# A change to a kernel

A Trainium2 kernel in raw Bass. Each change is traced through the code before it is run; then its result is given, and at the end why.

## The inputs

From the reference program:

~~~python
kernel_name = 'mk_adj_preln_d2_adj_512_130db9'
_drawn_inputs = setup_inputs
def setup_inputs(seed: int = 0):
    np.random.seed(seed)
    _w = jnp.asarray
    def _rec_inputs():
        import jax
        import jax.numpy as jnp
        _gk = jax.random.key(seed)
        x = 7.22e-05 + 1 * jax.random.normal(jax.random.fold_in(_gk, 1), (64, 256, 512), jnp.float32)
        _a = jax.random.bernoulli(jax.random.fold_in(_gk, 2), 0.125, (64, 256, 256))
        _a = jnp.logical_or(_a, jnp.swapaxes(_a, -1, -2))
        _a = jnp.logical_or(_a, jnp.eye(256, dtype=bool))
        _af = _a.astype(jnp.float32)
        _af = _af * jax.random.uniform(jax.random.fold_in(_gk, 3), (64, 256, 256), jnp.float32, 0.05, 1)
        adj = _af
        return x, adj
    x, adj = _rec_inputs()
    def _L0_gnn_setup():
        import jax, jax.numpy as jnp
        import numpy as np
        B, N, D = (8, 2048, 512)
        key = jax.random.key(seed)
        ks = jax.random.split(key, 8)
        scale = 0.5 / np.sqrt(D)
        x = jax.random.normal(ks[0], (B, N, D), dtype=jnp.float32)
        adj = jax.random.uniform(ks[1], (B, N, N), dtype=jnp.float32)
        Wq_w = jax.random.normal(ks[2], (D, D), dtype=jnp.float32) * scale
        Wk_w = jax.random.normal(ks[3], (D, D), dtype=jnp.float32) * scale
        Wv_w = jax.random.normal(ks[4], (D, D), dtype=jnp.float32) * scale
        Wq_b = jnp.zeros((D,), dtype=jnp.float32)
        Wk_b = jnp.zeros((D,), dtype=jnp.float32)
        Wv_b = jnp.zeros((D,), dtype=jnp.float32)
        return {'x': x, 'adj': adj, 'Wq_w': Wq_w, 'Wq_b': Wq_b, 'Wk_w': Wk_w, 'Wk_b': Wk_b, 'Wv_w': Wv_w, 'Wv_b': Wv_b}
    _L0_gnn_all = _L0_gnn_setup()
    _L0_gnn_in = {k: v for k, v in _L0_gnn_all.items() if k in ('Wq_w', 'Wq_b', 'Wk_w', 'Wk_b', 'Wv_w', 'Wv_b', )}
    del _L0_gnn_all
    def _L1_gnn_setup():
        import jax, jax.numpy as jnp
        import numpy as np
        EPS = 1e-06
        key = jax.random.key(seed)
        k1, k2, k3 = jax.random.split(key, 3)
        B, N, F, O = (8, 4096, 512, 512)
        x = jax.random.normal(k1, (B, N, F), dtype=jnp.float32)
        adj = jax.random.uniform(k2, (B, N, N), dtype=jnp.float32)
        W = jax.random.normal(k3, (O, 2 * F), dtype=jnp.float32) * (1.0 / np.sqrt(2 * F))
        return {'x': x, 'adj': adj, 'W': W}
    _L1_gnn_all = _L1_gnn_setup()
    _L1_gnn_in = {k: v for k, v in _L1_gnn_all.items() if k in ('W', )}
    del _L1_gnn_all
    return {
        "x": x,
        "adj": adj,
        "L0_gnn_Wq_w": _L0_gnn_in["Wq_w"],
        "L0_gnn_Wq_b": _L0_gnn_in["Wq_b"],
        "L0_gnn_Wk_w": _L0_gnn_in["Wk_w"],
        "L0_gnn_Wk_b": _L0_gnn_in["Wk_b"],
        "L0_gnn_Wv_w": _L0_gnn_in["Wv_w"],
        "L0_gnn_Wv_b": _L0_gnn_in["Wv_b"],
        "L1_gnn_W": _L1_gnn_in["W"],
    }
def setup_inputs(seed=0):
    import zlib
    import numpy as np
    out = dict(_drawn_inputs(seed))
    spreads = {'L0_gnn_Wq_b': (0.0, 0.1), 'L0_gnn_Wk_b': (0.0, 0.1), 'L0_gnn_Wv_b': (0.0, 0.1)}
    factors = {}
    for name, (base, spread) in spreads.items():
        noise = np.random.default_rng([zlib.crc32(name.encode()), seed]).standard_normal(out[name].shape)
        drawn = base * np.exp(spread * noise) if base else spread * noise
        out[name] = jnp.asarray(drawn.astype(out[name].dtype))
    for name, factor in factors.items():
        out[name] = (out[name] * factor).astype(out[name].dtype)
    return out
~~~

## The kernel

This version passes the check below. Parts that the changes do not touch are left out, as marked.

~~~python
from contextlib import ExitStack
import concourse.bass as bass
from concourse import mybir
F32 = mybir.dt.float32
F32R = mybir.dt.float32r
I32 = mybir.dt.int32
ALU = mybir.AluOpType
ACT = mybir.ActivationFunctionType
AX_X = mybir.AxisListType.X
P = 128
LN_EPS = 1e-5
DEG_EPS = 1e-6
Q = 32
A11, A12, S1, S3, S2, A22, S4 = range(1, 8)
B11, B21, T3, T1, T2, T4, B22 = range(1, 8)
PRODUCTS = (A11, A12, S1, S2, S3, A22, S4)
WEIGHTS = (B11, B21, T1, T2, T3, T4, B22)
ROUNDS = 2
# ... lines 19 to 25 stand in the diff
    return ROUNDS * p + r + 1
def gnn_layers(nc, x, x_t, adj, adj_t, wq, bq, wk, bk, wv_t, bv, w1_t, out):
    graphs, nodes, dim = x.shape
    G = 2
    PAIRS = graphs // G
    NT = nodes // P
    T = G * NT
    DT = dim // P
# ... lines 34 to 41 left out
    t_d = nc.dram_tensor("t_store", (2, P, DT, dim), F32, kind="Internal").ap()
    with ExitStack() as ctx:
        def sb(name, shape, dt=F32):
            return ctx.enter_context(nc.sbuf_tensor(name, shape, dt))
        def sem(name):
            return ctx.enter_context(nc.semaphore(name))
        n_h, n_l = sb("n_h", [P, DT, dim], F32R), sb("n_l", [P, DT, dim], F32R)
        wv_h, wv_l = sb("wv_h", [P, DT, dim], F32R), sb("wv_l", [P, DT, dim], F32R)
        mix_h = {m: sb(f"mix{m}_h", [P, 2, dim], F32R) for m in (B11, B21, T3, T4, B22)}
        mix_l = {m: sb(f"mix{m}_l", [P, 2, dim], F32R) for m in (B11, B21, T3, T4, B22)}
        mix_h[T1], mix_l[T1] = n_h[:, 0:2, :], n_l[:, 0:2, :]
        mix_h[T2], mix_l[T2] = n_h[:, 2:4, :], n_l[:, 2:4, :]
# ... lines 54 to 59 stand in the diff
                  S1: hT_h[:, 0, :], S2: hT_h[:, 1, :], S3: hT_h[:, 2, :], A22: hT_h[:, 3, :]}
        part_l = {A11: g_l[:, 0, :], A12: g_l[:, 1, :], S4: g_l[:, 0, :],
                  S1: hT_l[:, 0, :], S2: hT_l[:, 1, :], S3: hT_l[:, 2, :], A22: hT_l[:, 3, :]}
        kz_h, kz_l = sb("kz_h", [P, 4, 512], F32R), sb("kz_l", [P, 4, 512], F32R)
        v_h, v_l = sb("v_h", [P, T, dim], F32R), sb("v_l", [P, T, dim], F32R)
        w_h, w_l = sb("w_h", [P, G, NT, nodes], F32R), sb("w_l", [P, G, NT, nodes], F32R)
        at_h, at_l = sb("at_h", [P, T, nodes], F32R), sb("at_l", [P, T, nodes], F32R)
        x_in = sb("x_in", [P, T, dim])
        xb = sb("xb", [P, T, dim])
        x1 = sb("x1", [P, T, dim])
# ... lines 70 to 84 stand in the diff
        at_w = tuple(a[:, :, :].rearrange("p t n -> p (t n)").rearrange("p (k o) -> p k o", o=dim) for a in (at_h, at_l))
        ident = sb("ident", [P, P])
        diagonal = sb("diagonal", [P, P], I32)
        ones = sb("ones", [P, 2], F32R)
        minus_half = sb("minus_half", [P, NT])
# ... lines 90 to 102 left out
        sums, sum_inv = sb("sums", [P, T]), sb("sum_inv", [P, T])
        bank = [ctx.enter_context(nc.psum_tensor(f"bank{b}", [P, 512], F32)) for b in range(8)]
# ... lines 105 to 107 left out
        consts, ident_zero, ident_done = sem("consts"), sem("ident_zero"), sem("ident_done")
        diagonal_done = sem("diagonal_done")
        parts_done, setup_psum = sem("parts_done"), sem("setup_psum")
        n_high, n_split = sem("n_high"), sem("n_split")
        n_stored, n_loaded = sem("n_stored"), sem("n_loaded")
        t_stored, t_loaded = sem("t_stored"), sem("t_loaded")
        u_done, bias_columns_done = sem("u_done"), sem("bias_columns_done")
        wv_high, wv_split = sem("wv_high"), sem("wv_split")
        mixed, mix_high, mix_split = sem("mixed"), sem("mix_high"), sem("mix_split")
        b22_high, b22_split = sem("b22_high"), sem("b22_split")
        x_loaded, adj_loaded, adjT_loaded = sem("x_loaded"), sem("adj_loaded"), sem("adjT_loaded")
        h_turned, g_turned = sem("h_turned"), sem("g_turned")
        h_stored, g_stored = [sem(f"h_stored{g}") for g in range(G)], [sem(f"g_stored{g}") for g in range(G)]
        h_moved, g_moved = [sem(f"h_moved{g}") for g in range(G)], [sem(f"g_moved{g}") for g in range(G)]
# ... lines 122 to 127 left out
        h_done = [sem(f"h_done{n}") for n in range(2)]
        key_bias_done, xb_done = sem("key_bias_done"), sem("xb_done")
        deg_done = sem("deg_done")
        first_psum, first_high, first_split = sem("first_psum"), sem("first_high"), sem("first_split")
        hT_high, hT_split = sem("hT_high"), sem("hT_split")
        combined, part_high, part_split = sem("combined"), sem("part_high"), sem("part_split")
        at_high, at_split = sem("at_high"), sem("at_split")
        kp_psum, kp_high, kp_split = sem("kp_psum"), sem("kp_high"), sem("kp_split")
        v_psum, v_high, v_split = sem("v_psum"), sem("v_high"), sem("v_split")
        p_psum, z_summed = sem("p_psum"), sem("z_summed")
        p0_copied, u2_copied, u3_copied = sem("p0_copied"), sem("u2_copied"), sem("u3_copied")
        ha1_done, ha0_done = sem("ha1_done"), sem("ha0_done")
# ... lines 140 to 145 stand in the diff
        def steps(engine, first_step, step, last_step, final_step):
            first_step()
# ... lines 148 to 152 left out
        def is_first(i):
            return isinstance(i, int) and i == 1
# ... lines 155 to 169 left out
        def split_w(engine, i, g):
            engine.wait_ge(w_high, G * i + g + 1)
            engine.tensor_tensor(w_l[:, g], w[:, g], w_h[:, g].bitcast(F32), ALU.subtract).then_inc(w_split, 1)
        block = ctx.enter_context(nc.Block())
        @block.sync
        def _(sp):
            def load_x(i):
                sp.dma_start(x_in[:, :, :], x_d[i]).then_inc(x_loaded, 16)
            def load_adjT(i):
                sp.dma_start(adjT[:, :, :], adjT_d[i]).then_inc(adjT_loaded, 16)
# ... lines 180 to 199 stand in the diff
                sp.dma_start(t_d[1, :, 2 * k:2 * k + 2, :], at_w[1].bitcast(F32)).then_inc(t_stored, 16)
            def load_t(k):
                half = slice(2 * k, 2 * k + 2)
                sp.dma_start(n_h[:, half, :].bitcast(F32), t_d[0, :, half, :]).then_inc(t_loaded, 16)
                sp.dma_start(n_l[:, half, :].bitcast(F32), t_d[1, :, half, :]).then_inc(t_loaded, 16)
            def load_n(j, p):
                half = slice(2 * (p - 2), 2 * (p - 1))
                sp.wait_ge(p_psum, PER_PAIR * j + products_done(p, 1))
                sp.dma_start(n_h[:, half, :].bitcast(F32), n_d[0, :, half, :]).then_inc(n_loaded, 16)
                sp.dma_start(n_l[:, half, :].bitcast(F32), n_d[1, :, half, :]).then_inc(n_loaded, 16)
            def load_adj(i):
                sp.wait_ge(w_split, G * (i + 1))
                sp.dma_start(adj_in, adj_d[i]).then_inc(adj_loaded, 16)
            def store_out(j, src):
# ... lines 214 to 225 left out
            sp.dma_start(bv_b[:, :], bv.rearrange("(a d) -> a d", a=1).to_broadcast([P, dim])).then_inc(bv_loaded, 16)
# ... lines 227 to 233 left out
            sp.dma_start(x1[:, :, :], w1_t[0:dim].rearrange("(t p) o -> p t o", p=P)).then_inc(wh_loaded, 16)
            sp.wait_ge(xb_done, T)
            load_x(1)
            def first_step():
                store_blocks(0, 0, h_turned, NT, h_stored)
                store_t(0, T1)
                sp.wait_ge(h_stored[0], 16)
                load_turned(0, 0, h_moved)
                store_blocks(0, 1, h_turned, T, h_stored)
                sp.wait_ge(h_stored[1], 16)
# ... lines 244 to 247 left out
                sp.dma_start(n_d[0], n_h[:, :, :].bitcast(F32)).then_inc(n_stored, 16)
                sp.dma_start(n_d[1], n_l[:, :, :].bitcast(F32)).then_inc(n_stored, 16)
                sp.wait_ge(at_split, 1)
# ... lines 251 to 269 stand in the diff
                load_adjT(i + 1)
# ... lines 271 to 277 stand in the diff
                store_out(i - 1, x_in)
            steps(sp, first_step, step, last_step, final_step)
# ... lines 280 to 282 left out
        def _(pool):
# ... lines 284 to 290 left out
            pool.tensor_scalar(diagonal[:, :], ident[:, :], -1.0, None, ALU.mult).then_inc(diagonal_done, 1)
            def scale_and_shift(n, i, g):
                tiles = slice(NT * g, NT * g + NT)
                pool.wait_ge(moments_done[n], 2 * (G * i + g + 1))
# ... lines 295 to 310 left out
            def low_part(j, m):
                pool.wait_ge(part_high, 7 * j + m)
                pool.tensor_tensor(part_blocks(part_l[m]), part_source(j, m), part_blocks(part_h[m]).bitcast(F32),
                                   ALU.subtract).then_inc(part_split, 1)
# ... lines 315 to 359 left out
            def step(i):
# ... lines 361 to 363 left out
                scale_and_shift(0, i + 1, 0)
# ... lines 365 to 374 stand in the diff
                low_at(i)
# ... lines 376 to 398 left out
        def _(pe):
            def product(dst, terms, start=True, stop=True, more=False):
                for n, (lh, ll, rh, rl) in enumerate(terms):
# ... lines 402 to 404 left out
                    mm = pe.matmul(dst, ll, rh, start=False, stop=last, skip_group_check=more)
                return mm
            def turn_first(dt):
# ... lines 408 to 411 left out
                for t in range(T):
                    mm = pe.transpose(bank[TR_BANK + dt % 2][:, t * P:(t + 1) * P], h[:, t, dt * P:(dt + 1) * P], ident[:, :])
                mm.then_inc(first_psum, 1)
            for o in range(DT):
                pe.wait_ge(wqk_loaded[o], 32)
                for t in range(DT):
                    mm = pe.matmul(bank[t][:, :], xb[:, o, t * P:(t + 1) * P], x1[:, o, :],
# ... lines 419 to 427 left out
            pe.matmul(bank[5][:, :], ones_f, wb_parts[:, 0, :], start=True, stop=True).then_inc(setup_psum, 1)
# ... lines 429 to 432 left out
            pe.matmul(bank[4][:, DT:DT + 1], ones_f, sums[:, 0:1], start=True, stop=True).then_inc(setup_psum, 1)
            pe.wait_ge(n_split, DT)
            def kp(i, dt):
                cols = slice(dt * P, (dt + 1) * P)
                product(bank[KP_BANK[dt]][:, :],
                        [(n_h[:, c, cols], n_l[:, c, cols], hT_h[:, c, :], hT_l[:, c, :]) for c in range(DT)]
                        ).then_inc(kp_psum, 1)
# ... lines 440 to 444 left out
            def all_kp(i):
                pe.wait_ge(hT_split, T * i)
# ... lines 447 to 457 stand in the diff
                for kt in range(NT):
                    keys = slice(g * nodes + kt * P, g * nodes + (kt + 1) * P)
                    dst = bank[SCORE_BANK[g]][:, kt * nodes:(kt + 1) * nodes]
# ... lines 461 to 467 left out
                    else:
                        mm = product(dst, terms)
                mm.then_inc(score_psum, 1)
            def v(i, t):
                if t >= 2:
                    pe.wait_ge(exp_done, NT * (G * i + t - 1))
                rows = slice(t * P, (t + 1) * P)
                product(bank[V_BANK[t]][:, :], [(hT_h[:, c, rows], hT_l[:, c, rows], wv_h[:, c, :], wv_l[:, c, :])
# ... lines 476 to 488 stand in the diff
                if qt == 0:
                    pe.wait_ge(v_split, T * i + NT * (g + 1))
                    pe.wait_ge(w_split, G * i + g + 1)
                cols = slice(qt * P, (qt + 1) * P)
# ... lines 493 to 495 left out
            def strassen(j, p, r):
                part, weight = PRODUCTS[p], WEIGHTS[p]
                dst = {0: X_BANK, 1: Y_BANK, 2: Z_BANK, 3: X_BANK, 4: X_BANK, 5: X_BANK, 6: Z_BANK}[p][r]
                rows = [slice(c * ROUNDS * P + r * P, c * ROUNDS * P + (r + 1) * P) for c in range(2)]
                product(bank[dst][:, :],
                        [(part_h[part][:, rows[c]], part_l[part][:, rows[c]], mix_h[weight][:, c, :], mix_l[weight][:, c, :])
                         for c in range(2)], start=p < 3, more=p in (3, 4, 5, 6)).then_inc(p_psum, 1)
# ... lines 503 to 533 left out
            def step(i):
                j = i - 1
                layer0(i)
                pe.wait_ge(part_split, 7 * j + A11)
# ... lines 538 to 542 left out
                pe.wait_ge(part_split, 7 * j + A12)
                strassen(j, 1, 0)
                strassen(j, 1, 1)
                pe.wait_ge(part_split, 7 * j + S1)
                pe.wait_ge(t_loaded, 64 * j + 32)
                pe.wait_ge(v_split, T * i + 2)
                strassen(j, 2, 0)
                strassen(j, 2, 1)
                pe.wait_ge(part_split, 7 * j + S2)
                pe.wait_ge(t_loaded, 64 * (j + 1))
                pe.wait_ge(p0_copied, ROUNDS * j + 1)
                strassen(j, 3, 0)
                pe.wait_ge(p0_copied, ROUNDS * j + 2)
                strassen(j, 3, 1)
                pe.wait_ge(at_split, j + 1)
                pe.wait_ge(z_split, T * j + NT)
                pe.wait_ge(v_split, T * (i + 1))
                az(j, 0, AZ_BANK[0])
                pe.wait_ge(u2_copied, ROUNDS * j + 1)
                strassen(j, 4, 0)
# ... lines 563 to 568 stand in the diff
                pe.wait_ge(u3_copied, ROUNDS * j + 1)
                strassen(j, 5, 0)
                pe.wait_ge(u3_copied, ROUNDS * j + 2)
                strassen(j, 5, 1)
                pe.wait_ge(part_split, 7 * j + S4)
                pe.wait_ge(ha1_done, ROUNDS * j + 1)
                strassen(j, 6, 0)
                pe.wait_ge(ha1_done, ROUNDS * j + 2)
                strassen(j, 6, 1)
# ... lines 578 to 586 stand in the diff
                pe.wait_ge(y_done, T * j + 2)
                av(i, 2, AV_BANK[2])
                pe.wait_ge(y_done, T * j + 3)
                av(i, 3, AV_BANK[3])
            def last_step(i):
# ... lines 592 to 597 left out
                pe.wait_ge(part_split, 7 * j + A11)
                strassen(j, 0, 0)
                strassen(j, 0, 1)
                pe.wait_ge(part_split, 7 * j + A12)
                pe.wait_ge(x1_done, T * i + 1)
                strassen(j, 1, 0)
                pe.wait_ge(sum_inv_done, i + 1)
                strassen(j, 1, 1)
                pe.wait_ge(part_split, 7 * j + S1)
                pe.wait_ge(t_loaded, 64 * j + 32)
                pe.wait_ge(x1_done, T * i + 3)
                strassen(j, 2, 0)
                strassen(j, 2, 1)
                pe.wait_ge(part_split, 7 * j + S2)
                pe.wait_ge(t_loaded, 64 * (j + 1))
                pe.wait_ge(p0_copied, ROUNDS * j + 1)
                strassen(j, 3, 0)
                pe.wait_ge(p0_copied, ROUNDS * j + 2)
                strassen(j, 3, 1)
                pe.wait_ge(at_split, j + 1)
                pe.wait_ge(z_split, T * j + NT)
                pe.wait_ge(x1_done, T * (i + 1))
                az(j, 0, LAST_AZ_BANK[0])
                pe.wait_ge(u2_copied, ROUNDS * j + 1)
                strassen(j, 4, 0)
                pe.wait_ge(u2_copied, ROUNDS * j + 2)
                strassen(j, 4, 1)
                az(j, 1, LAST_AZ_BANK[1])
                pe.wait_ge(part_split, 7 * j + A22)
                pe.wait_ge(u3_copied, ROUNDS * j + 1)
                strassen(j, 5, 0)
                pe.wait_ge(u3_copied, ROUNDS * j + 2)
                strassen(j, 5, 1)
                pe.wait_ge(part_split, 7 * j + S4)
                pe.wait_ge(ha1_done, ROUNDS * j + 1)
                strassen(j, 6, 0)
                pe.wait_ge(ha1_done, ROUNDS * j + 2)
# ... lines 635 to 681 left out
        def _(act):
# ... lines 683 to 694 left out
            def high_mix(m):
                dst = at_w[0] if m in (T1, T2) else mix_h[m][:, :, :]
# ... lines 697 to 707 left out
            def high_kp(i, dt):
                act.wait_ge(kp_psum, DT * i + dt + 1)
                nc.scalar.activation(kz_h[:, dt, :], bank[KP_BANK[dt]][:, :], ACT.Identity,
                                     bias=kp_bias[:, dt:dt + 1]).then_inc(kp_high, 1)
            def exp(i, g):
                act.wait_ge(score_psum, G * i + g + 1)
# ... lines 714 to 716 left out
            def high_v(i, t):
                high(v_h[:, t, :], bank[V_BANK[t]][:, :], v_psum, T * i + t + 1, v_high)
            def high_w(i, g):
                act.wait_ge(w_done, G * i + g + 1)
                nc.scalar.activation(w_h[:, g], w[:, g], ACT.Copy).then_inc(w_high, 1)
# ... lines 722 to 728 stand in the diff
                nc.scalar.activation(ha1[r], bank[X_BANK[r]][:, :], ACT.Copy).then_inc(u3_copied, 1)
            def copy_u2(j, r):
                act.wait_ge(p_psum, PER_PAIR * j + products_done(3, r))
                nc.scalar.activation(u2[r], bank[X_BANK[r]][:, :], ACT.Copy).then_inc(u2_copied, 1)
            def high_z(j, t):
                g, r = divmod(t, NT)
                if g == 0:
                    high(kz_h[:, t, :], z_sum[r], z_summed, ROUNDS * j + r + 1, z_high)
                else:
                    high(kz_h[:, t, :], bank[X_BANK[r]][:, :], p_psum, PER_PAIR * j + products_done(5, r), z_high)
# ... lines 739 to 774 left out
            def layer0(i):
# ... lines 776 to 795 left out
                act.wait_ge(g_moved[0], 64 * (j + 1))
# ... lines 797 to 800 left out
            def step(i):
                j = i - 1
                layer0(i)
                act.wait_ge(g_turned, T * (j + 1))
# ... lines 805 to 809 left out
                act.wait_ge(combined, 4 * j + 1)
                high_part(j, S1)
                act.wait_ge(combined, 4 * j + 2)
# ... lines 813 to 832 stand in the diff
                high_z(j, 2)
                high_z(j, 3)
                act.wait_ge(p_psum, PER_PAIR * j + products_done(5, 1))
# ... lines 836 to 840 left out
            def last_step(i):
# ... lines 842 to 844 left out
                act.wait_ge(z_split, T * j)
                high_v(i, 2)
                high_v(i, 3)
                act.wait_ge(combined, 4 * j + 1)
                high_part(j, S1)
                act.wait_ge(combined, 4 * j + 2)
                high_part(j, S3)
                act.wait_ge(combined, 4 * j + 3)
                high_part(j, S2)
# ... lines 854 to 865 stand in the diff
                copy_u2(j, 1)
                act.wait_ge(w_split, G * (i + 1))
# ... lines 868 to 871 left out
            def final_step(i):
                j = i - 1
                act.wait_ge(p_psum, PER_PAIR * j)
                act.wait_ge(g_moved[0], 64 * (j + 1))
# ... lines 876 to 878 left out
                act.wait_ge(combined, 4 * j + 1)
                high_part(j, S1)
                act.wait_ge(combined, 4 * j + 2)
# ... lines 882 to 887 left out
                act.wait_ge(combined, 4 * j + 3)
                high_part(j, S2)
                high_z(j, 0)
# ... lines 891 to 896 stand in the diff
                act.wait_ge(y_done, T * j)
                copy_u3(j, 0)
                copy_u3(j, 1)
                high_z(j, 2)
# ... lines 901 to 903 left out
        def _(dve):
            def low(dst, src, high_part, high_done, count, done):
# ... lines 906 to 923 stand in the diff
                nc.vector.bn_stats(stats[n][:, t, :], src[:, t, :]).then_inc(stats_done[n], 1)
            def moments(n, i, g):
                tiles = slice(NT * g, NT * g + NT)
                dve.wait_ge(stats_done[n], T * i + NT * (g + 1))
                nc.vector.tensor_tensor(mean_sum[n][:, tiles], stats[n][:, tiles, 1], stats[n][:, tiles, 4],
                                        ALU.add).then_inc(moments_done[n], 1)
# ... lines 930 to 932 left out
                nc.vector.tensor_scalar(var_eps[n][:, tiles], mean_var[n][:, tiles, 1], LN_EPS, None,
                                        ALU.add).then_inc(moments_done[n], 1)
            def layer0_stats(i, g):
                dve.wait_ge(x_loaded, 16 * (i + 1))
                for t in range(NT * g, NT * (g + 1)):
                    tile_stats(0, x_in, t)
                moments(0, i, g)
            def degrees(i):
                dve.wait_ge(adj_loaded, 16 * (i + 1))
                nc.vector.tensor_reduce(deg[:, :], adj_last if is_last(i) else adj_in, AX_X, ALU.add).then_inc(deg_done, 1)
                dve.wait_ge(deg_done, 3 * i + 1)
                nc.vector.tensor_scalar(deg[:, :], deg[:, :], DEG_EPS, None, ALU.max).then_inc(deg_done, 1)
                dve.wait_ge(deg_done, 3 * i + 2)
                nc.vector.reciprocal(deg_inv[:, :], deg[:, :]).then_inc(deg_done, 1)
# ... lines 947 to 991 left out
            def weigh(i, g):
                if g == 0:
                    dve.wait_ge(adjT_loaded, 16 * (i + 1))
                dve.wait_ge(exp_done, T * i + NT * (g + 1))
                nc.vector.tensor_tensor(w[:, g], w[:, g], adjT[:, NT * g:NT * (g + 1), :], ALU.mult).then_inc(w_done, 1)
            def low_v(i, t):
                low(v_l[:, t, :], bank[V_BANK[t]][:, :], v_h[:, t, :], v_high, T * i + t + 1, v_split)
# ... lines 999 to 1006 left out
            def combine_s2(j):
                dve.wait_ge(part_split, 7 * j + S1)
                combine(staged(j), staged(j), quarter(0, 0), ALU.subtract)
# ... lines 1010 to 1026 left out
            def layer1_result(j, t, az_bank, place):
                g, r = divmod(t, NT)
                dve.wait_ge(az_psum, T * j + t + 1)
                if t == 0:
                    dve.wait_ge(part_split, 7 * j + S4)
                else:
                    dve.wait_ge(x2_done, T * j + t)
                dve.wait_ge(*((ha0_done, ROUNDS * j + r + 1) if g == 0 else (ha1_done, ROUNDS * j + r + 1)))
                nc.vector.scalar_tensor_tensor(out=y[:, :], in0=bank[az_bank][:, :],
                                               scalar=deg_inv[:, t:t + 1], in1=(u2, ha1)[g][r],
                                               op0=ALU.mult, op1=ALU.add).then_inc(y_done, 1)
                dve.wait_ge(y_done, T * j + t + 1)
                nc.vector.scalar_tensor_tensor(out=place[:, t, :], in0=y[:, :], scalar=0.0, in1=place[:, t, :],
                                               op0=ALU.max, op1=ALU.add).then_inc(x2_done, 1)
            def layer0_result(i, t, av_bank, dst, free=None):
                dve.wait_ge(xb_done, T * i + t + 1)
# ... lines 1043 to 1045 left out
                nc.vector.scalar_tensor_tensor(out=dst[:, t, :], in0=bank[av_bank][:, :],
                                               scalar=sum_inv[:, t:t + 1], in1=xb[:, t, :],
                                               op0=ALU.mult, op1=ALU.add).then_inc(x1_done, 1)
# ... lines 1049 to 1058 stand in the diff
                layer1_stats(i, 0, dst)
                layer0_result(i, 1, av_banks[1], dst, free)
                layer0_result(i, 2, av_banks[2], dst, free)
                layer1_stats(i, 1, dst)
# ... lines 1063 to 1067 left out
            def first_step():
# ... lines 1069 to 1082 left out
                for g in range(G):
                    split_w(dve, 0, g)
                low_v(0, 1)
                low_v(0, 2)
# ... lines 1087 to 1093 stand in the diff
                key_bias_of(1, 3)
                dve.wait_ge(mixed, 4)
                dve.wait_ge(mix_split, T2)
                finish_layer0(0, AV_BANK, x1, None)
# ... lines 1098 to 1136 stand in the diff
                key_bias_of(i + 1, 1)
                key_bias_of(i + 1, 2)
# ... lines 1139 to 1151 stand in the diff
                j = i - 1
                layer0(i)
                weigh(i, 1)
                low_v(i, 1)
                dve.wait_ge(x2_done, T * j)
                combine_s1(j)
# ... lines 1158 to 1164 stand in the diff
                sum_z(j, 0)
# ... lines 1166 to 1177 stand in the diff
                low_z(j, 3)
                dve.wait_ge(deg_done, 3 * (j + 1))
# ... lines 1180 to 1227 left out
~~~

## The check

Each version is built for the chip and then run in the instruction-level simulator with its race detector on. The run must end, and the outputs must be finite and agree with the reference within bounds. A version can fail by a data race, a semaphore race, a deadlock, NaN or inf, wrong values, a read of memory that it has not written, or a refusal by the build. The simulator fills memory that was never written with NaN and refuses most reads of bytes that still belong to an earlier tile.

## Change 1, to the kernel above

~~~diff
--- before.py
+++ after.py
@@ -19,7 +19,7 @@
 PER_PAIR = len(PRODUCTS) * ROUNDS
 X_BANK, Y_BANK, Z_BANK = (4, 2), (5, 6), (7, 3)
 KP_BANK, V_BANK, SCORE_BANK = (5, 6, 2, 7), (3, 7, 0, 1), (0, 1)
-AZ_BANK, AV_BANK, SUM_BANK = (1, 0, 4, 2), (3, 1, 0, 4), 7
+AZ_BANK, AV_BANK, SUM_BANK = (1, 0, 4, 2), (3, 1, 0, 4), 6
 LAST_AZ_BANK, LAST_AV_BANK, LAST_SUM_BANK = (1, 0, 7, 3), (5, 3, 7, 1), 6
 TR_BANK = 6
 def products_done(p, r):
@@ -54,6 +54,7 @@
         hT_h, hT_l = sb("hT_h", [P, DT, N], F32R), sb("hT_l", [P, DT, N], F32R)
         with nc.sbuf_tensor("g_full", [P, 2, 2, N], F32) as g_full:
             wz_raw = (g_full[:, 0], g_full[:, 1])
+            z_sum = (g_full[:, 0, 0, :], g_full[:, 1, 0, :])
             u2 = (g_full[:, 0, 1, :], g_full[:, 1, 1, :])
         g_h, g_l = sb("g_h", [P, 2, N], F32R), sb("g_l", [P, 2, N], F32R)
         part_h = {A11: g_h[:, 0, :], A12: g_h[:, 1, :], S4: g_h[:, 0, :],
@@ -70,15 +71,13 @@
         h = sb("h", [P, T, dim])
         y = sb("y", [P, dim])
         adjT = sb("adjT", [P, T, nodes])
-        z_full = sb("z_full", [P, ROUNDS, dim])
-        z_sum = (z_full[:, 0], z_full[:, 1])
         w = sb("w", [P, G, NT, nodes])
         ha1 = tuple(w[:, r, :, :].rearrange("p t n -> p (t n)") for r in range(ROUNDS))
         adj_in = w[:, :, :, :].rearrange("p g t n -> p (g t) n")
         wb_parts = w[:, :, :, :].rearrange("p g t n -> p g (t n)")
-        blocks = sb("blocks", [P, Q // 8, DT, NT, Q])
+        blocks = [sb(f"blocks{g}", [P, Q // 8, DT, NT, Q]) for g in range(G)]
         turned = sb("turned", [P, G, P // Q, DT, NT, Q])
-        adj_last = blocks[:, :, :, :, :].rearrange("p j c t b -> p (j c t b)").rearrange("p (t n) -> p t n", n=nodes)
+        adj_last = blocks[0][:, :, :, :, :].rearrange("p j c t b -> p (j c t b)").rearrange("p (t n) -> p t n", n=nodes)
         turned_w = turned[:, :, :, :, :, :].rearrange("p g i c t b -> p (g i c t b)").rearrange("p (t o) -> p t o", o=dim)
         wh_raw = (x1[:, 0:2, :], x1[:, 2:4, :])
         mix_raw = {B11: wz_raw[0], B21: wz_raw[1], B22: wh_raw[1], T3: wb_parts, T1: wh_raw[0], T2: wh_raw[1], T4: wz_raw[1]}
@@ -140,6 +139,7 @@
         z_high, z_split = sem("z_high"), sem("z_split")
         score_psum, exp_done = sem("score_psum"), sem("exp_done")
         w_done, w_high, w_split = sem("w_done"), sem("w_high"), sem("w_split")
+        sum_taken = sem("sum_taken")
         sum_psum, sum_inv_done = sem("sum_psum"), sem("sum_inv_done")
         av_psum, x1_done = sem("av_psum"), sem("x1_done")
         az_psum, y_done, x2_done = sem("az_psum"), sem("y_done"), sem("x2_done")
@@ -180,20 +180,21 @@
             def store_blocks(k, g, blocks_done, count, stored):
                 sp.wait_ge(blocks_done, count)
                 sp.dma_start(turned_d[k, g].rearrange("i a j n -> (i a) (j n)"),
-                             blocks[:, :, :, :, :].rearrange("p j c t b -> p (j c t b)")).then_inc(stored[g], 16)
+                             blocks[g][:, :, :, :, :].rearrange("p j c t b -> p (j c t b)")).then_inc(stored[g], 16)
             def load_turned(k, g, moved):
                 for jj in range(P // Q):
                     sp.dma_start(turned[jj * Q:(jj + 1) * Q, g].rearrange("a i c t b -> a i (c t b)"),
                                  turned_d[k, g, :, :, jj].rearrange("i a n -> a i n")).then_inc(moved[g], 16)
-            def move_g(j, with_t=True):
+            def move_g(j, between=None):
+                store_blocks(1, 0, g_turned, T * j + NT, g_stored)
+                if between is not None:
+                    between()
+                store_blocks(1, 1, g_turned, T * (j + 1), g_stored)
                 for g in range(G):
-                    store_blocks(1, g, g_turned, T * j + NT * (g + 1), g_stored)
-                    if with_t:
-                        if g == 0:
-                            sp.wait_ge(kp_psum, DT * (j + 2))
-                        load_t(g)
                     sp.wait_ge(g_stored[g], 16 * (j + 1))
                     load_turned(1, g, g_moved)
+            def parts_made(j, g):
+                sp.wait_ge(*((combined, 4 * (j + 1)) if g == 0 else (part_split, 7 * j + A22)))
             def store_t(k, done):
                 sp.wait_ge(mix_split, done)
                 sp.dma_start(t_d[0, :, 2 * k:2 * k + 2, :], at_w[0].bitcast(F32)).then_inc(t_stored, 16)
@@ -251,19 +252,25 @@
                 load_adjT(1)
             def step(i):
                 j = i - 1
-                sp.wait_ge(xb_done, T * (i + 1))
-                load_x(i + 1)
+                def next_x():
+                    sp.wait_ge(xb_done, T * (i + 1))
+                    load_x(i + 1)
+                move_g(j, next_x)
                 if is_first(i):
                     sp.wait_ge(n_stored, 32)
                     sp.wait_ge(t_stored, 64)
-                move_g(j)
+                sp.wait_ge(kp_psum, DT * (i + 1))
+                load_t(0)
+                load_t(1)
                 store_blocks(0, 0, h_turned, T * i + NT, h_stored)
+                store_blocks(0, 1, h_turned, T * (i + 1), h_stored)
                 load_n(j, 2)
-                load_n(j, 3)
-                store_blocks(0, 1, h_turned, T * (i + 1), h_stored)
-                load_turned(0, 0, h_moved)
-                sp.wait_ge(h_stored[1], 16 * (i + 1))
-                load_turned(0, 1, h_moved)
+                for g in range(G):
+                    parts_made(j, g)
+                    sp.wait_ge(h_stored[g], 16 * (i + 1))
+                    load_turned(0, g, h_moved)
+                    if g == 0:
+                        load_n(j, 3)
                 store_out(j, x1)
                 load_adj(i)
                 sp.wait_ge(at_split, i + 1)
@@ -271,7 +278,15 @@
             def last_step(i):
                 j = i - 1
                 move_g(j)
-                move_g(i, with_t=False)
+                sp.wait_ge(kp_psum, DT * (i + 1))
+                load_t(0)
+                load_t(1)
+                store_blocks(1, 0, g_turned, T * i + NT, g_stored)
+                store_blocks(1, 1, g_turned, T * (i + 1), g_stored)
+                for g in range(G):
+                    parts_made(j, g)
+                    sp.wait_ge(g_stored[g], 16 * (i + 1))
+                    load_turned(1, g, g_moved)
                 sp.dma_start(adj_last, adj_d[i]).then_inc(adj_loaded, 16)
                 store_out(j, x1)
             def final_step(i):
@@ -365,10 +380,8 @@
                 low_part(j, A11)
                 low_part(j, A12)
                 scale_and_shift(0, i + 1, 1)
-                low_part(j, S1)
-                low_part(j, S3)
                 split_w(pool, i, 1)
-                for m in (S2, A22, S4):
+                for m in (S1, S3, S2, A22, S4):
                     low_part(j, m)
                 for t in range(T):
                     low_hT(i + 1, t)
@@ -447,11 +460,11 @@
                 if not is_first(i):
                     pe.wait_ge(n_loaded, 64 * (i - 1))
                 kp(i, 0)
+                pe.wait_ge(sum_inv_done, i)
                 kp(i, 1)
                 if not is_first(i):
                     pe.wait_ge(y_done, T * (i - 1))
                 kp(i, 2)
-                pe.wait_ge(sum_inv_done, i)
                 kp(i, 3)
             def scores(i, g):
                 queries = slice(g * nodes, (g + 1) * nodes)
@@ -476,13 +489,12 @@
                                                 for c in range(DT)]).then_inc(v_psum, 1)
             def sum_weights(i, dst):
                 pe.wait_ge(w_split, G * (i + 1))
-                for t in range(T):
-                    g, qt = divmod(t, NT)
-                    cols = slice(qt * P, (qt + 1) * P)
+                every = bank[dst][:, :].rearrange("p (g n) -> p g n", g=G)
+                all_ones = ones[:, 0:1].to_broadcast([P, P])
+                for n, part in enumerate((w_h, w_l)):
                     for c in range(NT):
-                        pe.matmul(bank[dst][:, 2 * t:2 * t + 2], w_h[:, g, c, cols], ones[:, :], start=(c == 0), stop=False)
-                        mm = pe.matmul(bank[dst][:, 2 * t:2 * t + 2], w_l[:, g, c, cols], ones[:, :], start=False,
-                                       stop=(c == NT - 1))
+                        mm = pe.matmul(every, all_ones, part[:, :, c, :], start=(n == 0 and c == 0),
+                                       stop=(n == 1 and c == NT - 1))
                 mm.then_inc(sum_psum, 1)
             def av(i, t, dst):
                 g, qt = divmod(t, NT)
@@ -563,6 +575,7 @@
                 pe.wait_ge(u2_copied, ROUNDS * j + 2)
                 strassen(j, 4, 1)
                 az(j, 1, AZ_BANK[1])
+                sum_weights(i, SUM_BANK)
                 pe.wait_ge(part_split, 7 * j + A22)
                 if is_first(i):
                     pe.wait_ge(mix_split, T4)
@@ -578,9 +591,7 @@
                 pe.wait_ge(z_split, T * (j + 1))
                 az(j, 2, AZ_BANK[2])
                 az(j, 3, AZ_BANK[3])
-                pe.wait_ge(ha0_done, ROUNDS * j + 1)
-                sum_weights(i, SUM_BANK)
-                pe.wait_ge(ha0_done, ROUNDS * j + 2)
+                pe.wait_ge(ha0_done, ROUNDS * (j + 1))
                 av(i, 0, AV_BANK[0])
                 pe.wait_ge(y_done, T * j + 1)
                 av(i, 1, AV_BANK[1])
@@ -722,7 +733,7 @@
             def high_part(j, m):
                 nc.scalar.activation(part_blocks(part_h[m]), part_source(j, m), ACT.Copy).then_inc(part_high, 1)
             def copy_p0(j, r):
-                act.wait_ge(p_psum, PER_PAIR * j + products_done(0, r))
+                act.wait_ge(p_psum, PER_PAIR * j + products_done(0, ROUNDS - 1))
                 nc.scalar.activation(z_sum[r], bank[X_BANK[r]][:, :], ACT.Copy).then_inc(p0_copied, 1)
             def copy_u3(j, r):
                 act.wait_ge(p_psum, PER_PAIR * j + products_done(4, r))
@@ -813,20 +824,19 @@
                 high_part(j, S3)
                 relu_norm(0, x_in, i + 1, 2)
                 relu_norm(0, x_in, i + 1, 3)
+                act.wait_ge(combined, 4 * j + 3)
+                high_part(j, S2)
                 high_v(i, 3)
                 copy_p0(j, 0)
                 copy_p0(j, 1)
-                act.wait_ge(combined, 4 * j + 3)
-                high_part(j, S2)
                 high_part(j, A22)
                 high_z(j, 0)
                 high_z(j, 1)
                 act.wait_ge(combined, 4 * j + 4)
-                act.wait_ge(p_psum, PER_PAIR * j + products_done(0, 1))
+                act.wait_ge(z_split, T * j + NT)
                 high_part(j, S4)
                 copy_u2(j, 0)
                 copy_u2(j, 1)
-                act.wait_ge(z_split, T * j + NT)
                 act.wait_ge(w_split, G * (i + 1))
                 copy_u3(j, 0)
                 copy_u3(j, 1)
@@ -854,12 +864,13 @@
                 high_part(j, A22)
                 copy_p0(j, 0)
                 copy_p0(j, 1)
-                act.wait_ge(combined, 4 * j + 4)
-                high_part(j, S4)
                 high_z(j, 0)
+                high_z(j, 1)
                 relu_norm(1, x_in, i, 0)
                 relu_norm(1, x_in, i, 1)
-                high_z(j, 1)
+                act.wait_ge(combined, 4 * j + 4)
+                act.wait_ge(z_split, T * j + NT)
+                high_part(j, S4)
                 relu_norm(1, x_in, i, 2)
                 relu_norm(1, x_in, i, 3)
                 copy_u2(j, 0)
@@ -891,6 +902,7 @@
                 high_z(j, 1)
                 high_part(j, A22)
                 act.wait_ge(combined, 4 * j + 4)
+                act.wait_ge(z_split, T * j + NT)
                 high_part(j, S4)
                 copy_u2(j, 0)
                 copy_u2(j, 1)
@@ -906,18 +918,17 @@
                 dve.wait_ge(high_done, count)
                 nc.vector.tensor_tensor(dst, src, high_part.bitcast(F32), ALU.subtract).then_inc(done, 1)
             def turn(t, done):
-                nc.vector.transpose(blocks[:, :, :, t % NT, :].rearrange("p j c b -> p c j b"),
+                nc.vector.transpose(blocks[t // NT][:, :, :, t % NT, :].rearrange("p j c b -> p c j b"),
                                     h[:, t, :].rearrange("p (c j b) -> p c j b", c=DT, b=Q)).then_inc(done, 1)
             def turn_h(i, g):
                 dve.wait_ge(h_done[0], T * i + NT * (g + 1))
-                if g:
-                    dve.wait_ge(h_stored[0], 16 * i)
+                if not is_first(i):
+                    dve.wait_ge(g_stored[g], 16 * (i - 1))
                 for t in range(NT * g, NT * (g + 1)):
                     turn(t, h_turned)
             def turn_g(j, g):
                 dve.wait_ge(h_done[1], T * j + NT * (g + 1))
-                if g:
-                    dve.wait_ge(g_stored[0], 16 * (j + 1))
+                dve.wait_ge(h_stored[g], 16 * (j + 1))
                 for t in range(NT * g, NT * (g + 1)):
                     turn(t, g_turned)
             def tile_stats(n, src, t):
@@ -1049,10 +1060,18 @@
             def layer1_stats(i, t, src):
                 dve.wait_ge(x1_done, T * i + t + 1)
                 tile_stats(1, src, t)
-            def sum_inverses(i, sum_bank):
+            def sum_inverses(i, sum_bank, key_biases):
+                dve.wait_ge(key_bias_done, key_biases)
                 dve.wait_ge(sum_psum, i + 1)
-                every = bank[sum_bank][:, 0:2 * T].rearrange("p (t k) -> p t k", k=2)
-                nc.vector.reciprocal(sum_inv[:, :], every[:, :, 0]).then_inc(sum_inv_done, 1)
+                own = h[:, 0, :].rearrange("p (t n) -> p t n", t=T)
+                every = bank[sum_bank][:, :].rearrange("p (t n) -> p t n", t=T)
+                mask = diagonal[:, :].rearrange("p (a n) -> p a n", a=1).to_broadcast([P, T, P])
+                nc.vector.tensor_tensor(own.bitcast(I32), every.bitcast(I32), mask,
+                                        ALU.bitwise_and).then_inc(sum_taken, 1)
+                dve.wait_ge(sum_taken, 2 * i + 1)
+                nc.vector.tensor_reduce(sums[:, :], own, AX_X, ALU.add).then_inc(sum_taken, 1)
+                dve.wait_ge(sum_taken, 2 * i + 2)
+                nc.vector.reciprocal(sum_inv[:, :], sums[:, :]).then_inc(sum_inv_done, 1)
                 dve.wait_ge(sum_inv_done, i + 1)
             def finish_layer0(i, av_banks, dst, free):
                 layer0_result(i, 0, av_banks[0], dst, free)
@@ -1087,7 +1106,7 @@
                 key_bias_of(1, 0)
                 low_v(0, 3)
                 key_bias_of(1, 1)
-                sum_inverses(0, SUM_BANK)
+                sum_inverses(0, SUM_BANK, T + 1)
                 low_hT(1, 2)
                 low_hT(1, 3)
                 key_bias_of(1, 2)
@@ -1098,39 +1117,35 @@
             def layer0(i):
                 j = i - 1
                 low_kp(i, 0)
-                degrees(j)
+                turn_g(j, 0)
                 low_kp(i, 1)
-                dve.wait_ge(h_stored[1], 16 * i)
-                dve.wait_ge(hT_split, T * i)
-                turn_g(j, 0)
+                turn_g(j, 1)
                 low_kp(i, 2)
                 low_kp(i, 3)
-                turn_g(j, 1)
+                degrees(j)
                 low_v(i, 0)
                 weigh(i, 0)
             def step(i):
                 j = i - 1
                 layer0(i)
                 layer0_stats(i + 1, 0)
-                weigh(i, 1)
-                layer0_stats(i + 1, 1)
-                low_v(i, 1)
                 if not is_first(i):
                     dve.wait_ge(x2_done, T * j)
                 combine_s1(j)
                 combine_s3(j)
+                weigh(i, 1)
+                layer0_stats(i + 1, 1)
+                low_v(i, 1)
                 low_v(i, 2)
-                dve.wait_ge(g_stored[1], 16 * (j + 1))
+                combine_s2(j)
                 turn_h(i + 1, 0)
+                turn_h(i + 1, 1)
                 low_v(i, 3)
-                combine_s2(j)
                 sum_z(j, 0)
                 sum_z(j, 1)
                 low_z(j, 0)
                 low_z(j, 1)
                 combine_s4(j)
-                dve.wait_ge(part_split, 7 * j + A22)
-                turn_h(i + 1, 1)
                 key_bias_of(i + 1, 0)
                 sum_ha1(j, 0)
                 sum_ha1(j, 1)
@@ -1139,13 +1154,13 @@
                 low_z(j, 2)
                 key_bias_of(i + 1, 3)
                 low_z(j, 3)
+                sum_inverses(i, SUM_BANK, T * (i + 1) + 1)
                 dve.wait_ge(deg_done, 3 * (j + 1))
                 sum_ha0(j, 0)
                 layer1_result(j, 0, AZ_BANK[0], x1)
                 sum_ha0(j, 1)
                 layer1_result(j, 1, AZ_BANK[1], x1)
                 layer1_result(j, 2, AZ_BANK[2], x1)
-                sum_inverses(i, SUM_BANK)
                 layer1_result(j, 3, AZ_BANK[3], x1)
                 finish_layer0(i, AV_BANK, x1, 16 * (j + 1))
             def last_step(i):
@@ -1158,7 +1173,7 @@
                 combine_s3(j)
                 low_v(i, 2)
                 low_v(i, 3)
-                sum_inverses(i, LAST_SUM_BANK)
+                sum_inverses(i, LAST_SUM_BANK, T * (i + 1))
                 combine_s2(j)
                 finish_layer0(i, LAST_AV_BANK, x_in, None)
                 combine_s4(j)
@@ -1166,12 +1181,11 @@
                 low_z(j, 0)
                 sum_z(j, 1)
                 low_z(j, 1)
-                dve.wait_ge(h_done[1], T * i + NT)
-                dve.wait_ge(g_stored[1], 16 * (j + 1))
-                turn(0, g_turned)
-                dve.wait_ge(part_split, 7 * j + S4)
-                turn(1, g_turned)
-                turn_g(i, 1)
+                for g in range(G):
+                    dve.wait_ge(h_done[1], T * i + NT * (g + 1))
+                    dve.wait_ge(g_stored[g], 16 * (j + 1))
+                    for t in range(NT * g, NT * (g + 1)):
+                        turn(t, g_turned)
                 sum_ha1(j, 0)
                 sum_ha1(j, 1)
                 low_z(j, 2)
~~~

### Trace

1. Hunks in order.
   - `SUM_BANK` goes from 7 to 6.
   - `z_sum` moves from its own `z_full` to `g_full[:, r, 0, :]`.
   - `blocks` becomes two buffers, and `adj_last` aliases `blocks[0]`.
   - Semaphore `sum_taken` is new.
   - SP: `move_g` issues both stores first, then the loads; `parts_made` is new; `load_t(0)` and `load_t(1)` are adjacent; `step` and `last_step` are reordered.
   - Pool: `split_w(pool, i, 1)` now precedes S1 and S3.
   - PE: the `sum_inv_done` wait moves before `kp(i, 1)`; `sum_weights` becomes four matmuls of 512 columns and moves before `strassen(j, 5, 0)`.
   - ACT: `copy_p0` waits for both rounds; `high_part(j, S4)` waits for `z_split`; several parts are reordered.
   - DVE: `turn_h` and `turn_g` get new waits; `sum_inverses` masks a diagonal through `h[:, 0, :]`; the order in `layer0`, `step` and `last_step` changes.

2. Space. `z_full` gave 2*512*4 = 4096 bytes per partition. A second `blocks` costs 4*4*2*32*4 = 4096. The net is zero.

3. Where is `z_sum` now? `with nc.sbuf_tensor("g_full", ...)` closes before `g_h, g_l` are allocated, so the 8 KiB of `g_full` are most likely the bytes of `g_h` (4 KiB) and `g_l` (4 KiB). Then `z_sum[0]` is `g_h[:, 0]` and `z_sum[1]` is `g_l[:, 0]`, the high and low parts of A11 and later of S4. Product 0 reads both in both rounds. A copy after round 0 alone would spoil round 1, but `copy_p0` now waits for `products_done(0, ROUNDS - 1)`, which is 2 for j=0. S4 overwrites the same bytes: all three ACT steps have `act.wait_ge(z_split, T * j + NT)` before `high_part(j, S4)`, and `z_split` follows the last reads of `z_sum` by `high_z` and `low_z`. Pool's low S4 follows `part_high`. `u2` holds the A12 halves, which are disjoint.

4. Can that new wait deadlock? In `step`, DVE runs `sum_z`, `low_z(j, 0)`, `low_z(j, 1)`, then `combine_s4`; ACT has issued `high_z` 0 and 1 first. In `last_step`, ACT issues `high_z(j, 0)` and `high_z(j, 1)` before the wait; DVE's `sum_z(j, 1)` follows `low_z(j, 0)`, which needs only the first. PE's products 3 wait for `p0_copied`, and both rounds of product 0 precede them. No cycle there.

5. ACT in `last_step` now runs `relu_norm(1, x_in, i, 0)` before high S4, where S4 came first. That norm needs Pool's `scale_and_shift(1, i, 0)`. If Pool placed `low_part(j, S4)` ahead of that, Pool would wait for `part_high` while ACT waits for Pool. Pool's last step is left out. On DVE, `finish_layer0` precedes `combine_s4`, so the moments exist before S4 can, which favours a Pool order without the cycle. This stays a residual risk.

6. Two `blocks`. `turn_h(1, g)` has no wait: pair 0 is transposed on PE by `turn_first`, and SP's first store waits `h_turned` for only NT, so pair 1 is the first user. `turn_g(0, g)` waits `h_stored[g]` 16, the store of pair 1. `turn_h(2, g)` from `step(1)` waits `g_stored[g]` 16, the store of g for j=0. Middle trip i=5: `turn_g(4)` waits 80 and `turn_h(6)` waits 80, both the fifth store. The last step's explicit loop waits 16*(j+1), also right. `adj_last` is loaded after both `g_stored` waits of 16*(i+1).

7. The `turned` buffer. The DVE wait on `hT_split` before `turn_g` is gone; could `load_turned(1, 0)` overwrite h data still being split? `low_kp(i, 0)` needs the result of `kp(i, 0)`, and `all_kp` begins with `pe.wait_ge(hT_split, T * i)`. The turn comes after it on DVE. Closed through that chain. For the following h load, g=0 waits for `combined` 4*(j+1). `combine_s2` has waited `part_split` 7j+3, so the A11 and A12 splits are over, and S4 is the last combination. g=1 waits 7j+6, which covers S3 and A22.

8. SP waits. `next_x` waits `xb_done` T*(i+1), which the old order demanded even earlier. `load_t` waits `kp_psum` DT*(i+1), after which `n_h` is free. The h stores need the turns, which need `x_loaded` and the g stores, all issued before. `parts_made(j, 0)` needs products 0 and 1 and S2, none waiting for a later SP entry. `load_n(j, 3)` after it waits only for product 3.

9. `t_loaded`: PE takes 64j+32 while the four DMAs of `load_t` share one semaphore. The Trainium skill's DMA page warns that increments of two DMAs in flight can fill one count. Before, SP also did not wait for `load_t(0)` before issuing `load_t(1)`, though other work stood between. By the printed waits on SP the order of the two was not guarded then either, so likely the hazard is not created here; it is only closer in time. It is a small risk of C.

10. Bank 6. Its Y product for round 1 is read by `sum_z(j, 1)`; PE waits `z_split` T*j+NT before `az(j, 0)`, earlier than `sum_weights(i, SUM_BANK)`. The next writer, `kp(i+1, 1)`, follows `sum_inv_done` i+1. Bank 7 in `kp(i, 3)` follows `y_done`, or for i=1 the same `sum_inv_done`, behind which `low_v(0, 1)` lies on DVE. In the last step `strassen(j, 1, 1)` waits `sum_inv_done` i+1.

11. The arithmetic. Stationary is one column of ones broadcast to [128,128]; moving is `[P, 2, 256]`, 512 columns, one bank. Every row p holds the sum for query column g*256+n, over c=0,1 and high and low. `start` is set only on the first matmul of the four. Tile t, column p is the wanted value. `diagonal` is ident times -1 in int32, all bits set on the diagonal, so the AND keeps the fp32 bits exactly; the vector operand page says raw-bit AND is exact. The reduce adds one value and zeros. Only one tensor input is in PSUM.

12. Scratch `h[:, 0, :]`. At i=0 the wait is `key_bias_done` 5, pair 1's tile 0; at step i it is T*(i+1)+1; `turn_h` came before that. In the last step the g turn of j is over before `weigh`, whose chain leads to `sum_psum`. The next writer is the layer 1 norm, which depends on `moments(1, ...)` after `sum_inv_done`. `sum_taken` 2i+1 and 2i+2 order the three instructions.

13. Pool, ACT and DVE order in `step`. Pool's `split_w(i, 1)` needs `weigh(i, 1)`, now after `combine_s1` and `combine_s3`, which need `g_moved`; SP supplies that without either. ACT's high S2 needs `combine_s2`, which waits for low S1 after `split_w`; high S1 is already issued. High S2 now precedes `high_v(i, 3)`, though it writes `hT_h`, which `v(i, 3)` reads; high S1 and S3 already precede it with the same need, so the guard must lie in the left-out lines before S1. The location of `staged(j)` is also left out.

14. Weighing. No printed line shows a fault. The riskiest new access is `z_sum` over the A11 and S4 parts, closed by `act.wait_ge(z_split, T * j + NT)` and the two-round wait in `copy_p0`. Residual doubts are a deadlock through Pool's unseen last step and the place of `staged`. The forecast is a pass.

Verdict before the run: it passes the check (chance of passing: 77 in 100).

### Result

The version failed with a semaphore race.

~~~text
SemaphoreRace: PE (I-1114) waits for semaphore $120 t_loaded >= 32, which can be met by SP (I-119) (incremented it to 16), SP (I-120) (incremented it to 32) and also by SP (I-121) (incremented it to 48), SP (I-122) (incremented it to 64): on hardware the wait may pass after either.
~~~

## Trying a fix

Step 9 found this fault and rated it small: PE's I-1114 is the `64 * j + 32` wait at j = 0. SP's I-119 and I-120 are `load_t(0)`, I-121 and I-122 `load_t(1)`, issued adjacently. PE must count all four; both printed waits need that.

~~~diff
--- before.py
+++ after.py
@@ -557,5 +557,5 @@
                 strassen(j, 1, 1)
                 pe.wait_ge(part_split, 7 * j + S1)
-                pe.wait_ge(t_loaded, 64 * j + 32)
+                pe.wait_ge(t_loaded, 64 * (j + 1))
                 pe.wait_ge(v_split, T * i + 2)
                 strassen(j, 2, 0)
@@ -616,5 +616,5 @@
                 strassen(j, 1, 1)
                 pe.wait_ge(part_split, 7 * j + S1)
-                pe.wait_ge(t_loaded, 64 * j + 32)
+                pe.wait_ge(t_loaded, 64 * (j + 1))
                 pe.wait_ge(x1_done, T * i + 3)
                 strassen(j, 2, 0)
~~~

Each pair adds 64, so the new count needs all four loads. The next pair's loads follow `kp_psum`, which PE raises after this wait, so they cannot fill it. SP issues both halves without waiting for product 2, so no deadlock arises. No space is added. The remaining doubt is a second fault hidden by this one, in the reordered steps or left-out lines. Chance of passing: 72 in 100.

The patched version passed the check.

The pass confirms that counting all four loads closes the race; neither edit was run alone, and nothing ran on a chip. It cures the fault but over-orders: `strassen(j, 2, 0)` now waits for T2's loads too, giving up their overlap with product 2, and the later `t_loaded` wait is redundant. "PE must count all four" is too strong: with one semaphore per `load_t`, a wait for `32 * (j + 1)` on T1's would do. The printed code shows no further place to mend.

## Why change 1 failed

Where nothing else has already shown the waiting engine that the counted increments landed, a wait for part of the total that several DMAs add to a semaphore is safe only if each increment outside the part is ordered after the wait or after the increments that it counts. Here PE's wait means "both T1 loads landed", but nothing on SP holds T2's loads back until then. The Trainium skill's DMA page adds that each DMA's 16 arrives as separate engine completions, so fast engines may count T2 pieces while a slow one still owes T1, and `strassen(j, 2, 0)` could read stale weights.

In the passing kernel the `g_stored[0]` wait, turned loads and a `g_turned` wait stood between the two `load_t` calls. No printed wait there proves that T1 landed, so why the checker accepted it is not shown.

The trace in hindsight. Step 9 reached the place and dropped it. It concluded "the hazard is not created here; it is only closer in time" and called it "a small risk of C", as if a guard missing on SP in the passing kernel made the new adjacency harmless.

The old `move_g` had `sp.wait_ge(g_stored[g], 16 * (j + 1))`, `load_turned` and a `g_turned` wait between the two calls. Step 9 reduced these to "other work" and never listed them. The printed code of the change sufficed for the verdict: a wait for a partial total, nothing on SP between `load_t(0)` and `load_t(1)`, and nothing that PE had waited for that shows T1's loads landed.

Step 14 then wrote "No printed line shows a fault", which does not fit step 9's own finding. Step 8 checked only what `load_t` waits for, not whether the other load could meet its partial count. The deadlock doubted in step 5 did not occur when the patched version ran, and the patch leaves those lines alone.

To carry over. When several DMAs increment one semaphore, check every wait for less than their joint total: unless something else has already shown the waiting engine that the counted increments landed, each increment that the wait does not count must be ordered after that wait, or after the increments that it counts. Otherwise it can meet the wait.
